# A change to a kernel

A Trainium2 kernel in raw Bass. Each change is traced through the code before it is run; then its result is given, and at the end why.

## The inputs

From the reference program:

~~~python
kernel_name = 'mk_recurrent_d1_jaxref_r8_0f5f28'
~~~

The reference program's inputs, by name, type and shape:

~~~text
L0_attn_hidden_states: float32 [2, 1024, 512]
L0_attn_Wqkv: float32 [1536, 512]
L0_attn_q_ln_w: float32 [512]
L0_attn_q_ln_b: float32 [512]
L0_attn_k_ln_w: float32 [512]
L0_attn_k_ln_b: float32 [512]
L0_attn_Wout: float32 [512, 512]
L0_ffn_gate_w: int32 [512, 1792]
L0_ffn_gate_z: int32 [4, 1792]
L0_ffn_gate_s: float32 [4, 1792]
L0_ffn_up_w: int32 [512, 1792]
L0_ffn_up_z: int32 [4, 1792]
L0_ffn_up_s: float32 [4, 1792]
L0_ffn_down_w: int32 [1792, 512]
L0_ffn_down_z: int32 [14, 512]
L0_ffn_down_s: float32 [14, 512]
~~~

## The kernel

This version passes the check below. Parts that the changes do not touch are left out, as marked.

~~~python
from contextlib import ExitStack
import concourse.bass as bass
from concourse import mybir
F32 = mybir.dt.float32
F32R = mybir.dt.float32r
BF16 = mybir.dt.bfloat16
I32 = mybir.dt.int32
ALU = mybir.AluOpType
ACT = mybir.ActivationFunctionType
AX = mybir.AxisListType
P = 128
BATCH, SEQ, D = 2, 1024, 512
HEADS, HD = 32, 16
INNER = 1792
TOK = BATCH * SEQ
TILES = TOK // P
KT = D // P
IT = INNER // P
GH = 4
GROUPS = HEADS // GH
NG = BATCH * GROUPS
QT = SEQ // P
VW = HD + 1
# ... lines 24 to 28 left out
SCALE = HD ** -0.5
ROWS_MAX = 108
ROWS = 111
# ... lines 32 to 37 stand in the diff
        def sem(name):
            return ctx.enter_context(nc.semaphore(name))
        def sb_in(c):
            return lambda name, shape, dt: c.enter_context(nc.sbuf_tensor(name, shape, dt))
        sb = sb_in(ctx)
        bank = [ctx.enter_context(nc.psum_tensor(f"bank{n}", [P, 512], F32)) for n in range(4)]
        pair = [ctx.enter_context(nc.psum_tensor(f"pair{n}", [P, 2, 512], F32)) for n in range(2)]
        wo_hi = sb("wo_hi", [P, KT, D], F32R)
        wo_lo = sb("wo_lo", [P, KT, D], F32R)
        ident = sb("ident", [P, P], F32)
        identb = sb("identb", [P, P], BF16)
# ... lines 49 to 57 stand in the diff
        def as_slot(t, **sizes):
            flat = t[:, :, :].rearrange("p k s -> p (k s)").bitcast(BF16)
# ... lines 60 to 66 stand in the diff
            raw_out = sa("raw_out", [P, KT, D], F32)
            wq_hi = sa("wq_hi", [P, KT, 3 * D], F32R)
            wq_lo = sa("wq_lo", [P, KT, 3 * D], F32R)
            lnb = sa("lnb", [P, 4, D], F32)
# ... lines 71 to 81 left out
            mvq = sa("mvq", [P, 2, 2], F32)
            vex = sa("vex", [P, 3], F32)
# ... lines 84 to 90 stand in the diff
            ks.append(sbb("ks1", [P, GH, SEQ], BF16))
# ... lines 92 to 105 stand in the diff
            xc_lo = sc("xc_lo", [P, KT, 512], F32R)
            ws_hi = [sc(f"ws_hi{n}", [P, 3, 512], F32R) for n in range(2)]
            ws_lo = [sc(f"ws_lo{n}", [P, 3, 512], F32R) for n in range(2)]
            h_hi = [sc(f"h_hi{n}", [P, 512], F32R) for n in range(2)]
# ... lines 110 to 115 stand in the diff
        stk_in = [[sem(f"stk_in{n}_{b}") for b in range(2)] for n in range(2)]
        LOADS = (16 * 15, 16 * 14)
        def load(sp, i, s, b):
            cols = slice(b * 512, (b + 1) * 512)
            p0 = (i % 2) * 64
            for r, both in enumerate(((0, 0), (1, 0), (2, 0), (0, 1), (1, 1), (0, 2))):
                rows = slice(r * HD, (r + 1) * HD)
                src = stk[:, bass.ds(i // GROUPS, 1), bass.ds(p0, 64), bass.ds((i % GROUPS) // 2, 1), :, :]
                for a, dst in enumerate((qs[s][rows, b, :, :], ks[s][rows, :, cols])):
                    part = src[a].rearrange("a (j c) k w s -> w c (a j) (k s)", j=GH)[both[a]]
                    sp.dma_start(dst, part[:, :, cols]).then_inc(stk_in[s][b], 16)
            g = i % GROUPS
            sp.dma_start(qs[s][96:ROWS_MAX, b, :, :], qrows[bass.ds(g, 1), :, :, cols].rearrange("a p j s -> (a p) j s"))\
              .then_inc(stk_in[s][b], 16)
            sp.dma_start(ks[s][96:ROWS, :, cols], krows[bass.ds(g, 1), :, :, cols].rearrange("a p j s -> (a p) j s"))\
              .then_inc(stk_in[s][b], 16)
# ... lines 132 to 165 stand in the diff
        parts_of_plan = (spread(LATE[HEAD:], 0, OWN_END), spread(EARLY[:LATER_KEYS], OWN_END - 1, LOW_AT),
# ... lines 167 to 175 stand in the diff
        HEAD_ORDER = EARLY + LATE[:HEAD]
        PREP = len(HEAD_ORDER)
        number = ({x: n for n, x in enumerate(order)}, {x: n for n, x in enumerate(own)})
        def at(x, last):
            return number[last is True][x]
        def ring_bank(x, last):
            return b_m[(PREP + at(x, last)) % 3]
# ... lines 183 to 207 stand in the diff
        setup_done = sem("setup_done")
        whi_done, wlo_done = sem("whi_done"), sem("wlo_done")
        x_stat, x_mv, x_var, x_rstd, xn_done = sem("x_stat"), sem("x_mv"), sem("x_var"), sem("x_rstd"), sem("xn_done")
        xt_ps, xhi_done, xlo_done = sem("xt_ps"), sem("xhi_done"), sem("xlo_done")
        proj_v, proj_q, proj_k = sem("proj_v"), sem("proj_q"), sem("proj_k")
        v_copy, v_clip, v_out = sem("v_copy"), sem("v_clip"), [sem(f"v_out{u}") for u in range(2)]
        qk_clip, qk_stat, qk_mv, qk_mid = sem("qk_clip"), sem("qk_stat"), sem("qk_mv"), sem("qk_mid")
        qk_var, qk_rstd, qk_ln = sem("qk_var"), sem("qk_rstd"), sem("qk_ln")
# ... lines 216 to 232 left out
        with nc.Block() as block:
            @block.sync
            def _(sp):
# ... lines 236 to 244 left out
                def body(c, s, q, first, last):
                    if last:
                        for n in range(2):
                            sp.wait_ge(v_out[n], 8 * QT)
                            sp.wait_ge(part_out[n], 8 * QT)
                        for b in (1, 0):
                            load(sp, 0, 0, b)
                    for u in range(2):
                        t = 2 * c + u
                        if not last:
# ... lines 255 to 261 stand in the diff
                        sp.dma_start(vscr[t // QT, t % QT], vst[:, u, :, :].rearrange("p (g h) w -> p g (h w)", g=GROUPS))\
                          .then_inc(v_out[u], 16)
# ... lines 264 to 375 left out
            def _(dve):
# ... lines 377 to 444 left out
                def body(c, s, q, first, last):
                    for u in range(2):
# ... lines 447 to 473 left out
                        aggr(t, 0)
                        if prev:
# ... lines 476 to 486 stand in the diff
                for a in range(2):
                    rescale(t, a)
                for n in range(FILL_A, FILL_B):
                    take(dve, EARLY[n], b_m[n % 3], n)
                for a in range(2):
# ... lines 492 to 498 stand in the diff
                    pe.wait_ge(xn_done, t + 1)
                    if not (isinstance(t, int) and t < 1):
                        pe.wait_ge(xlo_done, t)
                    for kt in range(KT):
                        mm = pe.transpose(b_xt[:, kt * P:(kt + 1) * P], xn[:, kt * P:(kt + 1) * P], ident[:, :])
                    mm.then_inc(xt_ps, 1)
# ... lines 505 to 534 left out
                            qk_trans(t - 1)
                        project(t, u, 1, b_k, proj_k, (qk_clip, 2 * t))
# ... lines 537 to 542 stand in the diff
                    if n < 3:
# ... lines 544 to 546 left out
                    score(pe, 0, pc, b_m[n % 3], n)
# ... lines 548 to 567 stand in the diff
                    body(2 * ip + s, s, ip, None)
            for s in range(2):
                body(NG - 2 + s, s, NG // 2 - 1, s == 1)
        with nc.Block() as block:
            @block.sync
            def _(sp):
                def half_job(jj):
                    if not (isinstance(jj, int) and jj == 0):
                        sp.wait_ge(z_mul, jj)
                    sp.dma_start(zst[:, :].bitcast(I32), z_all[bass.ds(jj, 1), :].to_broadcast([P, HALF])).then_inc(z_in, 16)
# ... lines 578 to 584 stand in the diff
                def body(i, s, ip, last):
# ... lines 586 to 589 left out
                    else:
# ... lines 591 to 620 stand in the diff
                    pool.wait_ge(z_conv, jj + 1)
                    apart(pool, "pool")
                    pool.tensor_tensor(w, w, zst[:, :], ALU.subtract).then_inc(z_sub, 1)
# ... lines 624 to 640 stand in the diff
            @block.scalar
            def _(act):
                def send_d(s, b, done):
                    act.dma_start(qs[s][ROWS_MAX:ROWS, b, :, :].rearrange("a j (t c) -> a (j t) c", c=P), dt_sb[b][:, :])\
                       .then_inc(done, 16)
                def send_d1(s, count, n):
                    act.wait_ge(s_full[0], count)
                    act.activation(dt_sb[1][:, :], pair[0][0:48, 0, 0:P // 2].bitcast(BF16), ACT.Copy).then_inc(d_copied, 1)
                    act.wait_ge(d_copied, n)
                    send_d(s, 1, d1_in)
                def exps(i, e, p, last):
# ... lines 652 to 654 left out
                    act.activation(pr[e % 3][:, 2 * p:2 * p + 2, 0:w], pair[p][:, :, 0:w], ACT.Exp, scale=SCALE)\
# ... lines 656 to 661 stand in the diff
                    act.wait_ge(z_in, 48 * jj + 48)
# ... lines 663 to 682 left out
                        convert(3 * ip + 1)
# ... lines 684 to 714 stand in the diff
                def body(i, s, ip, last):
                    for h in range(PLACES):
                        ring(i, plan[h], last)
# ... lines 718 to 720 left out
            def _(pe):
                def ring(i, s, work, last=None):
# ... lines 723 to 738 stand in the diff
                def slot0_free(i, e, last):
                    if e == D1_AT + 1 and not last:
# ... lines 741 to 743 left out
                def second(i, s, e, p):
# ... lines 745 to 752 left out
                    mm.then_inc(s_full[p], 1)
                def pv(i, s, e):
                    qb, kt, c0 = STEPS[e]
                    pe.wait_ge(exp_done, 2 * NSTEP * i + 2 * e + 2)
                    if kt == 0:
                        pe.wait_ge(ot_done, EXTRA + 2 * i + 1 - qb)
                    for j in range(GH):
                        mm = pe.matmul(b_o[32 * j:32 * j + VW, c0:512], vs[s][:, kt, j * VW:(j + 1) * VW],
# ... lines 761 to 776 stand in the diff
                            pe.wait_ge(d1_in, 16 * i + 16)
# ... lines 778 to 800 left out
        def w_cols(n, it):
            rows = w_f[:, n * KT * INNER:(n + 1) * KT * INNER].rearrange("p (k c) -> p k c", k=KT)
# ... lines 803 to 809 stand in the diff
            sem("gu_done"), sem("silu_done"), sem("h_mul"), sem("hh_done"), sem("hl_done"), sem("down_done"))
        y_sum, y_silu, y_mul, y_add = sem("y_sum"), sem("y_silu"), sem("y_mul"), sem("y_add")
# ... lines 812 to 818 stand in the diff
            body(NB - 1, True)
        with nc.Block() as block:
            @block.sync
            def _(sp):
                def slot_used(b, u):
# ... lines 824 to 829 stand in the diff
                    if not last:
# ... lines 831 to 833 left out
                    for u in range(4):
                        if last:
                            sp.wait_ge(*((y_add, u // 2 + 1) if u % 2 else (xuse_p, C_P + 4 * b + u // 2 + 1)))
                        else:
                            sp.wait_ge(xuse_p, C_P + 4 * b + u + 1)
                        sp.dma_start(out_t[4 * b + u], s_sb[:, u, :]).then_inc(o_stored[u], 16)
                blocks(sp, body)
                for n in range(4):
# ... lines 842 to 848 stand in the diff
                    return pool.tensor_tensor(dst, src, hi.bitcast(F32), ALU.subtract)
                def w_gu(b, it):
                    s = it % 2
                    pool.wait_ge(wg_hi, IT * b + it + 1)
                    for n in range(2):
                        mm = low(ws_lo[s][:, n, :].rearrange("p (k c) -> p k c", k=KT), w_cols(n, it),
                                 ws_hi[s][:, n, :].rearrange("p (k c) -> p k c", k=KT))
                    mm.then_inc(wg_lo, 1)
# ... lines 857 to 863 left out
                def body(b, last):
# ... lines 865 to 873 left out
                    for u in range(4):
# ... lines 875 to 878 left out
                        pool.tensor_tensor(s_sb[:, u, :], s_sb[:, u, :], xin_c[:, u, :], ALU.add).then_inc(xuse_p, 1)
                blocks(pool, body)
            @block.scalar
# ... lines 882 to 895 stand in the diff
                def copy_s(b, u):
                    act.wait_ge(s_proj, 4 * b + u + 1)
                    act.wait_ge(o_stored[u], 16 * b + 16)
                    copy(s_sb[:, u, :], y[u][:, :]).then_inc(s_cp, 1)
                def w_gu(b, it):
                    for n in range(2):
                        mm = copy(ws_hi[it % 2][:, n, :].rearrange("p (k c) -> p k c", k=KT), w_cols(n, it))
                    mm.then_inc(wg_hi, 1)
                def w_d(b, it):
                    if it > 1 or (it == 0 and not isinstance(b, int)):
                        act.wait_ge(down_done, IT * b + it - 1)
                    copy(ws_hi[it % 2][:, 2, :], w_down(it)).then_inc(wd_hi, 1)
# ... lines 908 to 928 stand in the diff
                        act.activation(sg[it % 2][:, :], pair[it % 2][:, 0, :], ACT.Silu).then_inc(silu_done, 1)
                        if it + 2 < IT:
                            w_gu(b, it + 2)
                        elif it + 2 == IT and not last:
                            w_gu(b + 1, 0)
                        act.wait_ge(h_mul, IT * b + it + 1)
# ... lines 935 to 946 stand in the diff
                        if u < 3:
# ... lines 948 to 952 left out
                        act.activation(sg[u % 2][:, :], y[u][:, :], ACT.Silu).then_inc(y_silu, 1)
                blocks(act, body)
            @block.vector
            def _(dve):
                def norm(b, u, loaded):
                    t = 4 * b + u
                    dve.wait_ge(xc_in[u], loaded)
                    if u > 1:
# ... lines 961 to 969 stand in the diff
                    cols = slice(u * P, (u + 1) * P)
                    dve.tensor_tensor(xc_lo[:, :, cols], pair[u // 2][:, u % 2, :].rearrange("p (k c) -> p k c", k=KT),
                                      xc_hi[:, :, cols].bitcast(F32), ALU.subtract).then_inc(xc_l, 1)
                for u in range(4):
# ... lines 974 to 988 stand in the diff
                    if not last:
                        for u in range(4):
                            lo_x(b + 1, u)
                    for u in range(4):
                        dve.wait_ge(y_silu, C_YS + 4 * b + u + 1)
                        dve.tensor_tensor(s_sb[:, u, :], sg[u % 2][:, :], s_sb[:, u, :], ALU.mult).then_inc(y_mul, 1)
                        if last and u % 2:
                            dve.wait_ge(y_mul, 4 * b + u + 1)
                            dve.wait_ge(xc_in[u], 32 * b + 32)
                            dve.tensor_tensor(s_sb[:, u, :], s_sb[:, u, :], xin_c[:, u, :], ALU.add).then_inc(y_add, 1)
# ... lines 999 to 1013 stand in the diff
                        pe.wait_ge(h_mul, IT * b - 1 + u // 2)
                    for k in range(KT):
                        mm = pe.transpose(pair[u // 2][:, u % 2, k * P:(k + 1) * P], xnc[:, u % 2, k * P:(k + 1) * P], ident[:, :])
                    mm.then_inc(xc_tr, 1)
# ... lines 1018 to 1035 stand in the diff
                        for k in range(KT):
                            cols = slice(k * P, (k + 1) * P)
                            for n, (l, r) in enumerate(terms(ws_hi[s][:, g, cols], ws_lo[s][:, g, cols], xc_hi[:, k, :], xc_lo[:, k, :])):
                                mm = pe.matmul(pair[s][:, g, :], l, r, start=(k == 0 and n == 0), stop=(k == KT - 1 and n == 2))
                    mm.then_inc(gu_done, 1)
                def down(b, it):
# ... lines 1042 to 1045 left out
                    pe.wait_ge(hl_done, C_HL + IT * b + it + 1)
                    for t in range(4):
                        cols = slice(t * P, (t + 1) * P)
                        for n, (l, r) in enumerate(terms(h_hi[s][:, cols], h_lo[s][:, cols], ws_hi[s][:, 2, :], ws_lo[s][:, 2, :])):
                            mm = pe.matmul(y[t][:, :], l, r, start=(it == 0 and n == 0), stop=(it == IT - 1 and n == 2))
                        if it == IT - 1 and t < 3:
                            mm.then_inc(y_sum, 1)
                    mm.then_inc(down_done, 1)
# ... lines 1054 to 1068 stand in the diff
                        elif not last:
                            for u in range(4):
# ... lines 1071 to 1081 left out
    tri = np.zeros((P, 512), np.float32)
    tri[:, 512 - P:] = np.where(np.arange(P)[None, :] <= np.arange(P)[:, None], 0.0, -1e30)
    behind = np.where(np.arange(P)[:, None] > np.arange(P)[None, :], -1e30, 0.0).astype(np.float32)
# ... lines 1085 to 1094 left out
        for i, part in enumerate((h[n], mid[n], low[n])):
# ... lines 1096 to 1135 left out
~~~

## The check

Each version is built for the chip and then run in the instruction-level simulator with its race detector on. The run must end, and the outputs must be finite and agree with the reference within bounds. A version can fail by a data race, a semaphore race, a deadlock, NaN or inf, wrong values, a read of memory that it has not written, or a refusal by the build. The simulator fills memory that was never written with NaN and refuses most reads of bytes that still belong to an earlier tile.

## Change 1, to the kernel above

~~~diff
--- before.py
+++ after.py
@@ -32,6 +32,7 @@
 def build(nc, x, wproj, lnw, w_all, z_all, s_all, ident_in, identb_in, tri_in, behind_in, qrows, krows, out):
     stk = nc.dram_tensor("stk", [2, BATCH, P, KT, 3, SEQ], BF16).ap()
     vscr = nc.dram_tensor("vscr", [BATCH, QT, P, GROUPS, GH * VW], F32).ap()
+    oscr = nc.dram_tensor("oscr", [TOK // 512, GROUPS, P, 512], F32).ap()
     x_t = x.rearrange("b (t p) d -> (b t) p d", p=P)
     out_t = out.rearrange("b (t p) d -> (b t) p d", p=P)
     with ExitStack() as ctx:
@@ -49,9 +50,11 @@
         xmean = sb("xmean", [P, TILES], F32)
         xrstd = sb("xrstd", [P, TILES], F32)
         sg0 = sb("sg0", [P, 512], F32)
-        tri = sg0
-        mx0 = sb("mx0", [P, GH, 4], F32)
-        mx1 = sb("mx1", [P, 2, GH, 4], F32)
+        behind = sb("behind", [P, P], BF16)
+        mx0 = sb("mx0", [P, 2, 4, GH], F32)
+        mx1 = sb("mx1", [P, 3, 4, GH], F32)
+        dneg0 = sb("dneg0", [P, 16], F32)
+        dneg1 = sb("dneg1", [P, 16], F32)
         s_sb = sb("s_sb", [P, 4, 512], F32)
         xin_c = sb("xin_c", [P, 4, D], F32)
         oin_v = sb("oin_v", [P, QT * GH * VW], F32)
@@ -60,7 +63,6 @@
             return flat.rearrange("p (b j s) -> p b j s", j=GH, **sizes)
         qs, ks = [as_slot(s_sb, b=2)], [as_slot(xin_c, b=1)[:, 0]]
         vs = [oin_v[:, :].rearrange("p (t w) -> p t w", t=QT)]
-        oin = oin_v[:, 0:D]
         with ExitStack() as ca:
             sa = sb_in(ca)
             raw_qkv = sa("raw_qkv", [P, KT, 3 * D], F32)
@@ -84,7 +86,8 @@
             rsq = sa("rsq", [P, 2], F32)
             mhalf = sa("mhalf", [P, 1], F32)
         w_f = sb("w_f", [P, JOBS * INNER], F32)
-        o_sb = sb("o_sb", [P, NG, QT, GH * HD], F32)
+        num_c = sb("num_c", [P, KT, 512], F32)
+        den_c = sb("den_c", [P, KT, 512], F32)
         with ExitStack() as cb:
             sbb = sb_in(cb)
             qs.append(sbb("qs1", [P, 2, GH, 512], BF16))
@@ -92,14 +95,11 @@
             vs.append(sbb("vs1", [P, QT, GH * VW], F32))
             pr = [sbb(f"pr{n}", [P, GH, 512], F32) for n in range(3)]
             ot = sbb("ot", [P, 512], F32)
-            behind = sbb("behind", [P, P], BF16)
             zst = sbb("zst", [P, HALF], F32)
             sst = sbb("sst", [P, HALF], F32)
-            dneg = sbb("dneg", [P, 16], F32)
             dres = sbb("dres", [P, 16], F32)
             d3 = sbb("d3", [P, 3, 16], BF16)
             dt_sb = [sbb(f"dt{n}", [48, P], BF16) for n in range(2)]
-            rec = sbb("rec", [P, 2, 4, GH], F32)
         with ExitStack() as cc:
             sc = sb_in(cc)
             xc_hi = sc("xc_hi", [P, KT, 512], F32R)
@@ -110,6 +110,8 @@
             h_lo = [sc(f"h_lo{n}", [P, 512], F32R) for n in range(2)]
             sg = [sg0, sc("sg1", [P, 512], F32)]
             xnc = sc("xnc", [P, 2, D], F32)
+            oc_hi = sc("oc_hi", [P, KT, 512], F32R)
+            oc_lo = sc("oc_lo", [P, KT, 512], F32R)
         passed = {kind: sem(f"passed_{kind}") for kind in ("pool", "dve", "pe", "sp")}
         def apart(eng, kind):
             eng.sem_inc(passed[kind], 1)
@@ -132,34 +134,41 @@
             if b == 0:
                 sp.dma_start(vs[s][:, :, :], vscr[i // GROUPS, :, :, g, :].rearrange("t p w -> p t w"))\
                   .then_inc(stk_in[s][b], 16)
-        m_full, m_free, mx1_done, tri_done = sem("m_full"), sem("m_free"), sem("mx1_done"), sem("tri_done")
+        m_full, m_free, mx_set = sem("m_full"), sem("m_free"), sem("mx_set")
+        neg0_done, neg1_done, behind_in_sb = sem("neg0_done"), sem("neg1_done"), sem("behind_in_sb")
         b_m, b_o = bank[0:3], bank[3]
         STEPS = [(qb, kt, max(0, (kt - 4 * qb) * P)) for qb in (1, 0) for kt in range(4 * qb + 4)]
         NSTEP = len(STEPS)
         FIRST = 8
         diag = [kt >= 4 * qb for qb, kt, _ in STEPS]
-        def pieces(tiles):
-            return [(qt, j, k0, min(512, (qt + 1) * P - k0))
-                    for qt in tiles for j in range(GH) for k0 in range(0, (qt + 1) * P, 512)]
-        EARLY = sorted(pieces(range(4, 8)), key=lambda pc: -pc[2])
-        LATE = pieces(range(4))
-        HEAD = 8
-        LATER_KEYS = len(EARLY) // 2
+        def pieces(qt):
+            out = [(qt, qt * P, P, 0, GH)]
+            for k0 in range(0, qt * P, 512):
+                w = min(512, qt * P - k0)
+                n = 1 if w > 256 else 512 // w
+                out += [(qt, k0, w, j0, n) for j0 in range(0, GH, n)]
+            return out
+        def columns(pc):
+            return pc[2] * pc[4] * (2 if pc[1] == pc[0] * P else 1)
+        EARLY = sorted(sum((pieces(qt) for qt in range(4, 8)), []), key=lambda pc: pc[1] == 0)
+        LATE = sum((pieces(qt) for qt in range(4)), [])
+        HEAD = 5
+        LATER_KEYS = sum(pc[1] > 0 for pc in EARLY)
         PLACES = 3 * NSTEP
         OWN_END = 8
         LOW_AT = 15
         EARLY_END = 28
-        TAIL = 6
-        BEFORE = 4
-        D0_AT, D1_AT, O1_AT = 5, 10, 9
+        TAIL = 2
+        BEFORE = 1
+        D0_AT, D1_AT = 5, 10
         JOB_AT = 6
         def spread(lot, lo, hi):
             width = [w for e in range(NSTEP) for w in (512 - STEPS[e][2], 512 - STEPS[e][2], 512 - STEPS[e - 1][2])]
-            total, work = sum(width[lo:hi]), sum(pc[3] + 60 for pc in lot)
+            total, work = sum(width[lo:hi]), sum(columns(pc) + 60 for pc in lot)
             out, at, passed = {h: [] for h in range(PLACES)}, 0, 0
             for h in range(lo, hi):
                 passed += width[h]
-                while at < len(lot) and (h == hi - 1 or sum(pc[3] + 60 for pc in lot[:at]) < work * passed / total):
+                while at < len(lot) and (h == hi - 1 or sum(columns(pc) + 60 for pc in lot[:at]) < work * passed / total):
                     out[h].append(lot[at])
                     at += 1
             return out
@@ -167,9 +176,8 @@
                          spread(EARLY[LATER_KEYS:], LOW_AT, EARLY_END), spread(LATE[:HEAD - TAIL], EARLY_END, PLACES))
         plan = {h: sum((part[h] for part in parts_of_plan), []) for h in range(PLACES)}
         plan[3 * D0_AT + 2].append("D0")
-        plan[3 * O1_AT + 2].append("O1")
-        tail = LATE[HEAD - TAIL:HEAD] + ["O0"]
-        own = [x for h in range(PLACES) for x in plan[h] if x in LATE[HEAD:] or isinstance(x, str)] + ["O0"]
+        tail = LATE[HEAD - TAIL:HEAD]
+        own = [x for h in range(PLACES) for x in plan[h] if x in LATE[HEAD:] or isinstance(x, str)]
         order = [x for h in range(PLACES) for x in plan[h]] + tail
         RING = len(order)
         assert RING % 3 == 0
@@ -183,25 +191,30 @@
         def base(i):
             return PREP + RING * i
         def take(dve, pc, b, n):
-            qt, j, k0, w = pc
-            src = b[:, 0:w]
-            dst = mx0[:, j, qt:qt + 1] if qt < 4 else mx1[:, k0 // 512, j, qt - 4:qt - 3]
+            qt, k0, w, j0, n_heads = pc
+            part = (2 if qt > 3 else 1) if k0 == qt * P else k0 // 512
+            dst = (mx0[:, part, qt, j0:j0 + n_heads] if qt < 4 else mx1[:, part, qt - 4, j0:j0 + n_heads])
             dve.wait_ge(m_full, n + 1)
-            if k0 + w == (qt + 1) * P:
-                apart(dve, "dve")
-                dve.tensor_tensor_reduce(out=src, in0=src, in1=tri[:, 512 - w:512], scale=1.0,
-                                         scalar=-3.0e38, op0=ALU.add, op1=ALU.max, accum_out=dst).then_inc(m_free, 1)
-            else:
-                dve.tensor_reduce(dst, src, AX.X, ALU.max).then_inc(m_free, 1)
+            dve.tensor_reduce(dst, b[:, 0:n_heads * w].rearrange("p (j c) -> p j c", c=w), AX.X, ALU.max).then_inc(m_free, 1)
         def score(pe, s, pc, b, n):
-            qt, j, k0, w = pc
+            qt, k0, w, j0, n_heads = pc
             if not (isinstance(n, int) and n < 3):
                 pe.wait_ge(m_free, n - 2)
-            pe.matmul(b[:, 0:w], qs[s][0:ROWS_MAX, qt // 4, j, (qt % 4) * P:(qt % 4 + 1) * P],
-                      ks[s][0:ROWS_MAX, j, k0:k0 + w], start=True, stop=True).then_inc(m_full, 1)
-        def over_halves(dve, n):
+            mask = k0 == qt * P
+            if mask:
+                pe.matmul(b[:, :], behind[:, :], identb[:, :].unsqueeze(1).to_broadcast([P, GH, P]), start=True, stop=False)
+            for j in range(n_heads):
+                mm = pe.matmul(b[:, j * w:(j + 1) * w], qs[s][0:ROWS_MAX, qt // 4, j0 + j, (qt % 4) * P:(qt % 4 + 1) * P],
+                               ks[s][0:ROWS_MAX, j0 + j, k0:k0 + w], start=not mask, stop=not mask or j == n_heads - 1)
+            mm.then_inc(m_full, 1)
+        def negate0(dve, n):
             dve.wait_ge(m_free, n)
-            dve.tensor_tensor(mx1[:, 0, :, :], mx1[:, 0, :, :], mx1[:, 1, :, :], ALU.max).then_inc(mx1_done, 1)
+            dve.tensor_reduce(dneg0[:, :].rearrange("p (j t) -> p j t", j=GH), mx0[:, :, :, :].rearrange("p c t j -> p j t c"),
+                              AX.X, ALU.max, negate=True).then_inc(neg0_done, 1)
+        def negate1(dve, n):
+            dve.wait_ge(m_free, n)
+            dve.tensor_reduce(dneg1[:, :].rearrange("p (j t) -> p j t", j=GH), mx1[:, :, :, :].rearrange("p c t j -> p j t c"),
+                              AX.X, ALU.max, negate=True).then_inc(neg1_done, 1)
         raw_in, x_in = [sem(f"raw_in{kt}") for kt in range(KT)], [sem(f"x_in{u}") for u in range(2)]
         cst_in, lnw_in, wo_in = sem("cst_in"), sem("lnw_in"), sem("wo_in")
         wo_hi_done, wo_lo_done = sem("wo_hi_done"), sem("wo_lo_done")
@@ -255,7 +268,7 @@
                             sp.wait_ge(xn_done, t + 1)
                             sp.dma_start(xin[:, u, :], x_t[t + 2]).then_inc(x_in[u], 16)
                         if first and u == 1:
-                            sp.dma_start(tri[:, :], tri_in).then_inc(tri_done, 16)
+                            sp.dma_start(behind[:, :], behind_in).then_inc(behind_in_sb, 16)
                             sp.dma_start(raw_out[:, :, :], wproj[:, :, 3 * D:].rearrange("k p c -> p k c"))\
                               .then_inc(wo_in, 16)
                         sp.wait_ge(v_clip, t + 1)
@@ -476,11 +489,13 @@
                             residual(t - 1, 1 - u, 1, s if u == 1 else 1 - s)
                 tile_pairs(dve, body)
                 t = TILES - 1
-                dve.wait_ge(tri_done, 16)
+                dve.memset(mx0[:, :, :, :], -3.0e38).then_inc(mx_set, 1)
+                dve.memset(mx1[:, :, :, :], -3.0e38).then_inc(mx_set, 1)
                 clip(t, 1)
                 stats(t, 1)
                 center(t, 0)
                 aggr(t, 1)
+                dve.wait_ge(mx_set, 2)
                 for n in range(FILL_A):
                     take(dve, EARLY[n], b_m[n % 3], n)
                 center(t, 1)
@@ -492,7 +507,7 @@
                     residual(t, 1, a, 1)
                 for n in range(FILL_B, len(EARLY)):
                     take(dve, EARLY[n], b_m[n % 3], n)
-                over_halves(dve, len(EARLY))
+                negate1(dve, len(EARLY))
             @block.tensor
             def _(pe):
                 def x_trans(t):
@@ -537,6 +552,7 @@
                 tile_pairs(pe, body)
                 for n, pc in enumerate(EARLY):
                     if n == 0:
+                        pe.wait_ge(behind_in_sb, 16)
                         pe.wait_ge(stk_in[0][1], LOADS[1])
                     if n == LATER_KEYS:
                         pe.wait_ge(stk_in[0][0], LOADS[0])
@@ -548,20 +564,27 @@
         xc_in, xuse_d, xuse_p = [sem(f"xc_in{n}") for n in range(4)], sem("xuse_d"), sem("xuse_p")
         def load_x(sp, b, u):
             sp.dma_start(xin_c[:, u, :], x_t[4 * b + u]).then_inc(xc_in[u], 16)
-        mask_in = sem("mask_in")
         s_full = [sem(f"s_full{n}") for n in range(2)]
         exp_done, pv_done = sem("exp_done"), sem("pv_done")
         d_chain, d_copied, d0_in, d1_in = sem("d_chain"), sem("d_copied"), sem("d0_in"), sem("d1_in")
-        ot_done, rec_done, o_clear = sem("ot_done"), sem("rec_done"), sem("o_clear")
+        ot_done, o_clear, ot_out, on_in = sem("ot_done"), sem("o_clear"), sem("ot_out"), sem("on_in")
         z_in, z_conv, z_sub, z_mul = sem("z_in"), sem("z_conv"), sem("z_sub"), sem("z_mul")
         USES = (NSTEP + 1, NSTEP)
         D1_USE = D1_AT + 1
         EXTRA = 1
         PV0 = 3
+        CH = 4
+        OT0 = 16
         def full(i, e, p, last):
             return USES[p] * i + e + 1 + (1 + (e > D1_AT and not last) if p == 0 else 0)
         def full_d1(i):
             return USES[0] * i + D1_USE + 2
+        def load_on(sp, b):
+            for n, g in enumerate(range(GROUPS)):
+                rows = slice((g % 2) * 64, (g % 2) * 64 + 64)
+                src = oscr[bass.ds(b, 1), g, :, :].rearrange("a (j r) s -> (a j) r s", j=GH)
+                sp.dma_start(num_c[rows, g // 2, :], src[:, 0:HD, :]).then_inc(on_in, 16)
+                sp.dma_start(den_c[rows, g // 2, :], src[:, HD:HD + 1, :].to_broadcast([GH, HD, 512])).then_inc(on_in, 16)
         def groups(eng, body):
             with eng.Fori(0, NG // 2 - 1) as ip:
                 for s in range(2):
@@ -578,7 +601,11 @@
                     sp.dma_start(sst[:, :], s_all[bass.ds(jj, 1), :].to_broadcast([P, HALF])).then_inc(z_in, 16)
                     sp.dma_start(w_f[:, bass.ds(jj * HALF, HALF)].bitcast(I32), w_all[bass.ds(jj, 1)].rearrange("a p c -> (a p) c"))\
                       .then_inc(z_in, 16)
-                sp.dma_start(behind[:, :], behind_in).then_inc(mask_in, 16)
+                def store_o(i, k):
+                    sp.wait_ge(ot_done, EXTRA + 2 * i + k + 1)
+                    apart(sp, "sp")
+                    dst = oscr[bass.ds(2 * (i // GROUPS) + 1 - k, 1), bass.ds(i % GROUPS, 1), :, :]
+                    sp.dma_start(dst.rearrange("a b p s -> (a b p) s"), ot[:, :]).then_inc(ot_out, 16)
                 for b in (1, 0):
                     load(sp, 1, 1, b)
                 half_job(0)
@@ -591,30 +618,34 @@
                         sp.wait_ge(pv_done, PV0 + NSTEP * i)
                         for u in range(4):
                             load_x(sp, 0, u)
+                        sp.wait_ge(ot_out, OT0 + 16 * 2 * GROUPS)
+                        load_on(sp, 0)
                     if last is None:
                         sp.wait_ge(pv_done, PV0 + NSTEP * i + FIRST)
                         apart(sp, "sp")
                         load(sp, i + 2, s, 1)
+                    store_o(i, 0)
+                    if last is None:
                         sp.wait_ge(pv_done, PV0 + NSTEP * i + NSTEP)
                         apart(sp, "sp")
                         load(sp, i + 2, s, 0)
+                    store_o(i, 1)
                 groups(sp, body)
+                sp.wait_ge(ot_out, OT0 + 16 * 2 * NG)
             @block.gpsimd
             def _(pool):
                 pool.sem_inc(ot_done, EXTRA)
                 pool.sem_inc(pv_done, PV0)
-                def chain(mx, n):
-                    apart(pool, "pool")
-                    pool.tensor_scalar(dneg[:, :], mx.rearrange("p j t -> p (j t)"), -1.0, None, ALU.mult).then_inc(d_chain, 1)
-                    pool.wait_ge(d_chain, 5 * n + 1)
+                pool.sem_inc(ot_out, OT0)
+                def chain(dneg, n):
                     apart(pool, "pool")
                     pool.tensor_copy(d3[:, 0, :], dneg[:, :]).then_inc(d_chain, 1)
-                    pool.wait_ge(d_chain, 5 * n + 2)
+                    pool.wait_ge(d_chain, CH * n + 1)
                     pool.tensor_tensor(dres[:, :], dneg[:, :], d3[:, 0, :], ALU.subtract).then_inc(d_chain, 1)
-                    pool.wait_ge(d_chain, 5 * n + 3)
+                    pool.wait_ge(d_chain, CH * n + 2)
                     apart(pool, "pool")
                     pool.tensor_copy(d3[:, 1, :], dres[:, :]).then_inc(d_chain, 1)
-                    pool.wait_ge(d_chain, 5 * n + 4)
+                    pool.wait_ge(d_chain, CH * n + 3)
                     pool.tensor_tensor(d3[:, 2, :], dres[:, :], d3[:, 1, :], ALU.subtract).then_inc(d_chain, 1)
                 def job(jj):
                     w = w_f[:, bass.ds(jj * HALF, HALF)]
@@ -624,17 +655,17 @@
                     pool.wait_ge(z_sub, jj + 1)
                     apart(pool, "pool")
                     pool.tensor_tensor(w, w, sst[:, :], ALU.mult).then_inc(z_mul, 1)
-                pool.wait_ge(mx1_done, 1)
-                chain(mx1[:, 0, :, :], 0)
+                pool.wait_ge(neg1_done, 1)
+                chain(dneg1, 0)
                 def body(i, s, ip, last):
-                    pool.wait_ge(m_free, base(i) + at(LATE[-1], last) + 1)
+                    pool.wait_ge(neg0_done, i + 1)
                     pool.wait_ge(s_full[0], USES[0] * i + 1)
-                    chain(mx0[:, :, :], 2 * i + 1)
+                    chain(dneg0, 2 * i + 1)
                     job(3 * ip + (0, 2)[s])
                     if not last:
-                        pool.wait_ge(mx1_done, i + 2)
+                        pool.wait_ge(neg1_done, i + 2)
                         pool.wait_ge(m_full, base(i) + at("D0", last) + 1)
-                        chain(mx1[:, 0, :, :], 2 * i + 2)
+                        chain(dneg1, 2 * i + 2)
                     if s == 0:
                         job(3 * ip + 1)
                 groups(pool, body)
@@ -656,6 +687,7 @@
                        .then_inc(exp_done, 1)
                 def copy_o(i, k):
                     act.wait_ge(pv_done, PV0 + NSTEP * i + (FIRST, NSTEP)[k])
+                    act.wait_ge(ot_out, OT0 + 16 * (2 * i + k))
                     act.activation(ot[:, :], b_o[:, :], ACT.Copy).then_inc(ot_done, 1)
                 def convert(jj):
                     w = w_f[:, bass.ds(jj * HALF, HALF)]
@@ -684,31 +716,20 @@
                 groups(act, body)
             @block.vector
             def _(dve):
-                def normalise(i, k, last):
-                    work, qb = ("O1", "O0")[k], 1 - k
-                    dve.wait_ge(m_full, base(i) + at(work, last) + 1)
-                    src = ring_bank(work, last)[:, :].rearrange("p (t j w) -> p t j w", t=4, j=GH)
-                    dve.reciprocal(rec[:, k, :, :], src[:, :, :, HD]).then_inc(rec_done, 1)
-                    dve.wait_ge(rec_done, 2 * i + k + 1)
-                    dst = o_sb[:, bass.ds(i, 1), 4 * qb:4 * qb + 4, :].rearrange("p a t (j d) -> p (a t) j d", j=GH)
-                    dve.tensor_tensor(dst, src[:, :, :, 0:HD], rec[:, k, :, :].unsqueeze(3).to_broadcast([P, 4, GH, HD]),
-                                      ALU.mult).then_inc(m_free, 1)
                 def ring(i, work, last=None):
                     for x in work:
                         if x == "D0":
                             dve.wait_ge(m_full, base(i) + at(x, last) + 1)
                             apart(dve, "dve")
                             dve.tensor_copy(dt_sb[0][:, :], ring_bank(x, last)[0:48, 0:P // 2].bitcast(BF16)).then_inc(m_free, 1)
-                        elif isinstance(x, str):
-                            normalise(i, int(x == "O0"), last)
                         elif x in LATE[HEAD:] or not last:
-                            if x == EARLY[0]:
-                                dve.wait_ge(d_chain, 10 * i + 1)
-                            if x == LATE[0]:
-                                dve.wait_ge(d_chain, 10 * i + 6)
                             take(dve, x, ring_bank(x, last), base(i) + at(x, last))
                             if x == EARLY[-1]:
-                                over_halves(dve, base(i) + at(x, last) + 1)
+                                dve.wait_ge(d_chain, 2 * CH * i + CH)
+                                negate1(dve, base(i) + at(x, last) + 1)
+                            if x == LATE[-1]:
+                                dve.wait_ge(d_chain, 2 * CH * i + CH)
+                                negate0(dve, base(i) + at(x, last) + 1)
                 dve.memset(b_o[:, :], 0.0).then_inc(o_clear, 1)
                 for n in range(len(EARLY), PREP):
                     take(dve, HEAD_ORDER[n], b_m[n % 3], n)
@@ -723,16 +744,13 @@
                     for x in work:
                         if isinstance(x, str):
                             pe.wait_ge(m_free, base(i) + at(x, last) - 2)
-                            if x == "D0":
-                                trans_d(2 * i + 1, ring_bank(x, last), m_full)
-                            else:
-                                trans_o(i, int(x == "O0"), ring_bank(x, last))
+                            trans_d(2 * i + 1, ring_bank(x, last), m_full)
                         elif x in LATE[HEAD:]:
                             score(pe, s, x, ring_bank(x, last), base(i) + at(x, last))
                         elif not last:
                             score(pe, 1 - s, x, ring_bank(x, last), base(i) + at(x, last))
                 def trans_d(n, to, done):
-                    pe.wait_ge(d_chain, 5 * n + 5)
+                    pe.wait_ge(d_chain, CH * n + CH)
                     apart(pe, "pe")
                     pe.transpose(to[0:48, 0:P // 2].bitcast(BF16), d3[:, :, :].rearrange("p a b -> p (a b)"), identb[:, :])\
                       .then_inc(done, 1)
@@ -761,16 +779,10 @@
                                        pr[e % 3][:, j, 0:512 - c0], start=(kt == 0), stop=(kt == 4 * qb + 3),
                                        tile_position=(0, 32 * j))
                     mm.then_inc(pv_done, 1)
-                def trans_o(i, k, to):
-                    pe.wait_ge(ot_done, EXTRA + 2 * i + k + 1)
-                    for t in range(4):
-                        mm = pe.transpose(to[:, t * P:(t + 1) * P], ot[:, t * P:(t + 1) * P], ident[:, :])
-                    mm.then_inc(m_full, 1)
                 for n in range(len(EARLY), PREP):
                     score(pe, 0, HEAD_ORDER[n], b_m[n % 3], n)
                 trans_d(0, pair[0][:, 0, :], s_full[0])
                 pe.wait_ge(o_clear, 1)
-                pe.wait_ge(mask_in, 16)
                 def body(i, s, ip, last):
                     for e in range(NSTEP):
                         if e == 0:
@@ -803,7 +815,7 @@
             return rows[:, :, it * P:(it + 1) * P]
         def w_down(it):
             return w_f[:, 2 * KT * INNER + it * D:2 * KT * INNER + (it + 1) * D]
-        o_in, o_tr, o_hi, o_lo, s_proj, s_cp = sem("o_in"), sem("o_tr"), sem("o_hi"), sem("o_lo"), sem("s_proj"), sem("s_cp")
+        o_rec, o_div, o_hi, o_lo, s_proj, s_cp = sem("o_rec"), sem("o_div"), sem("o_hi"), sem("o_lo"), sem("s_proj"), sem("s_cp")
         xc_tr, xc_h, xc_l = sem("xc_tr"), sem("xc_h"), sem("xc_l")
         wg_hi, wg_lo, wd_hi, wd_lo = sem("wg_hi"), sem("wg_lo"), sem("wd_hi"), sem("wd_lo")
         gu_done, silu_done, h_mul, hh_done, hl_done, down_done = (
@@ -812,7 +824,9 @@
         o_stored = [sem(f"o_stored{n}") for n in range(4)]
         y = bank
         NB = TOK // 512
-        C_P, C_OTR, C_YS, C_HL, C_ST = 4, 1, 4, 2, 16
+        C_P, C_YS, C_HL, C_ST = 4, 4, 2, 16
+        ON = 16 * 2 * GROUPS
+        ON_AT = 4
         def blocks(eng, body):
             with eng.Fori(0, NB - 1) as b:
                 body(b, False)
@@ -824,6 +838,10 @@
                     sp.wait_ge(xuse_p, 4 * b + u + 1)
                     sp.wait_ge(xuse_d, 4 * b + u + 1)
                 def body(b, last):
+                    if not last:
+                        sp.wait_ge(o_div, KT * (b + 1))
+                        apart(sp, "sp")
+                        load_on(sp, b + 1)
                     for u in range(4):
                         slot_used(b, u)
                         load_x(sp, b if last else b + 1, u)
@@ -842,7 +860,7 @@
                     sp.wait_ge(o_stored[n], C_ST + 4 * TILES)
             @block.gpsimd
             def _(pool):
-                for s_, n in ((xuse_p, C_P), (o_tr, C_OTR), (y_silu, C_YS), (hl_done, C_HL),
+                for s_, n in ((xuse_p, C_P), (y_silu, C_YS), (hl_done, C_HL),
                               *((o_stored[n], C_ST) for n in range(4))):
                     pool.sem_inc(s_, n)
                 def low(dst, src, hi):
@@ -882,14 +900,11 @@
             def _(act):
                 def copy(dst, src):
                     return act.activation(dst, src, ACT.Copy)
-                def load_o(b, u):
-                    act.wait_ge(o_tr, 4 * b + u + 1)
-                    t = 4 * b + u
-                    src = o_sb[:, bass.ds((t // QT) * GROUPS, GROUPS), bass.ds(t % QT, 1), :]
-                    copy(oin[:, :].rearrange("p (g a w) -> p g a w", g=GROUPS, a=1), src).then_inc(o_in, 1)
-                def hi_o(b, u):
-                    act.wait_ge(o_tr, C_OTR + 4 * b + u + 1)
-                    copy(h_hi[u % 2][:, :], pair[1][:, u % 2, :]).then_inc(o_hi, 1)
+                def hi_o(b, k):
+                    act.wait_ge(o_div, KT * b + k + 1)
+                    if not isinstance(b, int) or b > 0:
+                        act.wait_ge(s_proj, 4 * b)
+                    copy(oc_hi[:, k, :], num_c[:, k, :]).then_inc(o_hi, 1)
                 def hi_x(b, u):
                     act.wait_ge(xc_tr, 4 * b + u + 1)
                     copy(xc_hi[:, :, u * P:(u + 1) * P], pair[u // 2][:, u % 2, :].rearrange("p (k c) -> p k c", k=KT)).then_inc(xc_h, 1)
@@ -908,21 +923,13 @@
                 w_gu(0, 0)
                 for u in range(4):
                     hi_x(0, u)
-                load_o(0, 0)
                 w_gu(0, 1)
+                for k in range(KT):
+                    hi_o(0, k)
                 w_d(0, 0)
                 def body(b, last):
-                    load_o(b, 1)
-                    hi_o(b, 0)
-                    load_o(b, 2)
-                    hi_o(b, 1)
-                    copy_s(b, 0)
-                    load_o(b, 3)
-                    hi_o(b, 2)
-                    copy_s(b, 1)
-                    hi_o(b, 3)
-                    copy_s(b, 2)
-                    copy_s(b, 3)
+                    for u in range(4):
+                        copy_s(b, u)
                     for it in range(IT):
                         act.wait_ge(gu_done, IT * b + it + 1)
                         act.wait_ge(hl_done, IT * b + it + 1)
@@ -935,12 +942,13 @@
                         if it > 1:
                             act.wait_ge(down_done, IT * b + it - 1)
                         copy(h_hi[it % 2][:, :], sg[it % 2][:, :]).then_inc(hh_done, 1)
+                        if ON_AT < it <= ON_AT + KT and not last:
+                            hi_o(b + 1, it - ON_AT - 1)
                         if it + 1 < IT:
                             w_d(b, it + 1)
                         elif not last:
                             for u in range(4):
                                 hi_x(b + 1, u)
-                            load_o(b + 1, 0)
                             w_gu(b + 1, 1)
                             w_d(b + 1, 0)
                     for u in range(4):
@@ -961,9 +969,15 @@
                         dve.wait_ge(xc_tr, 4 * b + u - 1)
                     dve.tensor_scalar(xnc[:, u % 2, :], xin_c[:, u, :], xmean[:, bass.ds(t, 1)], xrstd[:, bass.ds(t, 1)],
                                       ALU.subtract, ALU.mult).then_inc(xuse_d, 1)
-                def lo_o(b, u):
-                    dve.wait_ge(o_hi, 4 * b + u + 1)
-                    dve.tensor_tensor(h_lo[u % 2][:, :], pair[1][:, u % 2, :], h_hi[u % 2][:, :].bitcast(F32), ALU.subtract)\
+                def divide(b, k):
+                    if k == 0:
+                        dve.wait_ge(on_in, ON * (b + 1))
+                    dve.reciprocal(den_c[:, k, :], den_c[:, k, :]).then_inc(o_rec, 1)
+                    dve.wait_ge(o_rec, KT * b + k + 1)
+                    dve.tensor_tensor(num_c[:, k, :], num_c[:, k, :], den_c[:, k, :], ALU.mult).then_inc(o_div, 1)
+                def lo_o(b, k):
+                    dve.wait_ge(o_hi, KT * b + k + 1)
+                    dve.tensor_tensor(oc_lo[:, k, :], num_c[:, k, :], oc_hi[:, k, :].bitcast(F32), ALU.subtract)\
                        .then_inc(o_lo, 1)
                 def lo_x(b, u):
                     dve.wait_ge(xc_h, 4 * b + u + 1)
@@ -974,15 +988,21 @@
                     norm(0, u, 16)
                 for u in range(4):
                     lo_x(0, u)
+                for k in range(KT):
+                    divide(0, k)
+                for k in range(KT):
+                    lo_o(0, k)
                 def body(b, last):
-                    for u in range(4):
-                        lo_o(b, u)
                     for it in range(IT):
                         s = it % 2
                         dve.wait_ge(silu_done, IT * b + it + 1)
                         dve.tensor_tensor(sg[s][:, :], pair[s][:, 1, :], sg[s][:, :], ALU.mult).then_inc(h_mul, 1)
                         dve.wait_ge(hh_done, IT * b + it + 1)
                         dve.tensor_tensor(h_lo[s][:, :], sg[s][:, :], h_hi[s][:, :].bitcast(F32), ALU.subtract).then_inc(hl_done, 1)
+                        if ON_AT <= it < ON_AT + KT and not last:
+                            divide(b + 1, it - ON_AT)
+                        if ON_AT + 2 <= it < ON_AT + 2 + KT and not last:
+                            lo_o(b + 1, it - ON_AT - 2)
                         if it >= IT - 2 and not last:
                             for u in range(2 * (it - IT + 2), 2 * (it - IT + 3)):
                                 norm(b + 1, u, 32 * b + 32)
@@ -999,15 +1019,6 @@
                 blocks(dve, body)
             @block.tensor
             def _(pe):
-                def trans_o(b, u):
-                    if u == 0:
-                        pe.wait_ge(xc_l, 4 * b + 4)
-                    pe.wait_ge(o_in, 4 * b + u + 1)
-                    if u > 1:
-                        pe.wait_ge(o_lo, 4 * b + u - 1)
-                    for k in range(KT):
-                        mm = pe.transpose(pair[1][:, u % 2, k * P:(k + 1) * P], oin[:, k * P:(k + 1) * P], ident[:, :])
-                    mm.then_inc(o_tr, 1)
                 def trans_x(b, u):
                     pe.wait_ge(xuse_d, 4 * b + u + 1)
                     if not isinstance(b, int) and u % 2 == 0:
@@ -1018,18 +1029,19 @@
                 def terms(l_hi, l_lo, r_hi, r_lo):
                     return (l_lo, r_hi), (l_hi, r_lo), (l_hi, r_hi)
                 def s_project(b, u):
-                    pe.wait_ge(o_lo, 4 * b + u + 1)
+                    if u == 0:
+                        pe.wait_ge(o_lo, KT * b + KT)
                     pe.wait_ge(y_silu, 4 * b + u + 1)
                     for k in range(KT):
-                        cols = slice(k * P, (k + 1) * P)
-                        for n, (l, r) in enumerate(terms(h_hi[u % 2][:, cols], h_lo[u % 2][:, cols], wo_hi[:, k, :], wo_lo[:, k, :])):
+                        cols = slice(u * P, (u + 1) * P)
+                        for n, (l, r) in enumerate(terms(oc_hi[:, k, cols], oc_lo[:, k, cols], wo_hi[:, k, :], wo_lo[:, k, :])):
                             mm = pe.matmul(y[u][:, :], l, r, start=(k == 0 and n == 0), stop=(k == KT - 1 and n == 2))
                     mm.then_inc(s_proj, 1)
                 def gate_up(b, it):
                     s = it % 2
                     pe.wait_ge(wg_lo, IT * b + it + 1)
-                    if it == 1:
-                        pe.wait_ge(o_lo, 4 * b + 4)
+                    if it == 0:
+                        pe.wait_ge(xc_l, 4 * b + 4)
                     elif it > 1:
                         pe.wait_ge(h_mul, IT * b + it - 1)
                     for g in range(2):
@@ -1054,15 +1066,9 @@
                 for u in range(4):
                     trans_x(0, u)
                 def body(b, last):
-                    trans_o(b, 0)
                     gate_up(b, 0)
-                    trans_o(b, 1)
-                    s_project(b, 0)
-                    trans_o(b, 2)
-                    s_project(b, 1)
-                    trans_o(b, 3)
-                    s_project(b, 2)
-                    s_project(b, 3)
+                    for u in range(4):
+                        s_project(b, u)
                     for it in range(IT):
                         if it + 1 < IT:
                             gate_up(b, it + 1)
~~~

### Trace

1. Hunks in order.
   - DRAM scratch `oscr` [4, 8, 128, 512] is added.
   - `tri`, `oin`, `o_sb`, `rec` and `dneg` go. `behind`, `mx0` [P,2,4,GH], `mx1` [P,3,4,GH], `dneg0/1`, `num_c`, `den_c` (SBUF) and `oc_hi/lo` in scope cc come in.
   - `pieces`, `take`, `score` and the ring constants are rewritten. `negate0/1` replace `over_halves`.
   - Phase A: `behind` is loaded on sp, the maxima are memset, and a pe wait on `behind_in_sb` is added.
   - Phase B: `store_o`, `load_on` and `ot_out` appear; the chain length goes from 5 to 4; the O0/O1 ring work goes.
   - Phase C: `divide`, `hi_o`, `lo_o` and `s_project` work on transposed tiles; `trans_o` and `load_o` go.

2. Space. `o_sb` held 16·8·64·4 = 32768 B per partition. `num_c` and `den_c` take 8192 B each, so 16 KiB is freed in the common area. `behind` adds 256 B, and `mx0`, `mx1`, `dneg0/1` grow it by about 256 B. Scope cc gains 16 KiB. Phase A keeps its own tensors in ca, which closes before `w_f`. The net is near zero for cc, the common part falls for cb, and ca gains under 1 KiB. The full total cannot be formed, since lines are left out.

3. Piece counts. qt=4: one diagonal; k0=0, w=512, n=1 gives four; total 5. qt=5: diagonal, k0=0 four, k0=512 w=128, n=4, one; total 6. qt=6: w=256, n=2, two; total 7. qt=7: w=384, n=1, four; total 9. EARLY is 27. LATE: qt=0 gives 1; qt=1 (w=128, n=4) 2; qt=2 (w=256, n=2) 3; qt=3 (w=384, n=1) 5; total 11. EARLY with k0=0 numbers 16, so `LATER_KEYS` = 27−16 = 11, matching the sort. HEAD=5, so PREP=32. The ring holds 27+11+"D0" = 39, divisible by 3. The printed assert holds.

4. Does `LATE[:HEAD-TAIL]` with `tail` cover the ring? 3 + 2 = 5, with LATE[5:] as own, 6 places. qt=3 has five pieces at LATE[6:11], and LATE[5] is qt=2's last. `own` for the last group has 6+1 = 7 entries; only `at(..., True)` uses it. `take` of EARLY and LATE[:HEAD] is skipped there. Equality checks such as `x in LATE[HEAD:]` compare tuples or strings safely.

5. Does a piece's max target match? `take` puts qt=7, k0=512, w=384 in part 1 and k0=0 in part 0; the diagonal k0=896 goes to part 2. For qt=4, k0=512 is diagonal, part 2, and part 1 keeps the memset −3e38. For qt=5, k0=512 ≠ 640, part 1. For qt<4, k0=0 with qt>0 is part 0, and the diagonal is part 1; qt=0 has k0=0 = qt·P, so part 1, and part 0 keeps −3e38. Every slot is written. The dneg order is (j t), with `mx` viewed as p j t c and reduced over c. This matches the old `mx.rearrange("p j t -> p (j t)")`.

6. Mask matmul: `behind` as lhsT [k, m] and identb as rhs give out[m, n] = behind[n, m] repeated per head. `behind` is −1e30 where row > column, so key n > query m is masked. That is causal. Then four matmuls with start=False accumulate into disjoint column ranges whose bits the first set; `stop` is true on the last. Without the mask, each head's matmul has start=True in the same bank on disjoint columns. The Trainium skill's PSUM page says `first_mm` clears bits over the bank and not data; each such group is a single matmul, so nothing later accumulates and the data stays. The bf16 mask beside bf16 qs/ks is consistent.

7. Was `behind` loaded before pe reads it? `behind_in_sb` is raised by the phase A load under `first and u == 1`, and pe waits for 16 before the first EARLY piece. `identb` was already in use by transposes; its load and setup lines are left out. In phase A does pe observe `identb`? Only `ident` use is printed, but both are presumably loaded under `cst_in`, unseen.

8. Memset ordering: `mx_set` reaches 2 before the first `take` on dve. The maxima are read by `negate0` after group 0's LATE[-1]. `negate1` waits `m_free` = 27.

9. WAR on dneg: `negate1` in body i waits `d_chain` ≥ 8i+4. Chain 0 ends at 4, chain 2i ends at 8i+4; chain 2i's readers of `dneg1` are done. `negate0` in body i waits the same 8i+4. The previous reader of `dneg0` is chain 2(i−1)+1 = 2i−1, ending at 8i. Covered. `mx0` overwritten by HEAD pieces of group i+1: dve wrote `neg0_done` reading mx0 earlier in its own queue. Does LATE[-1] precede them? LATE[HEAD:] lies in places 0 to 8, LATE[:3] from place 28. The queue order is right. EARLY of the next group begins at place OWN_END−1 = 7, and `negate1` was issued in the previous body.

10. Same-engine RAW: `negate0` waits `m_free` ≥ base+at+1, which counts its final take, and all earlier takes on dve precede. HEAD pieces taken in the previous body precede it too. For the last group, base(15)+at(own) continues the count: base is PREP+39·15, and the ring in group 14 ended there.

11. d3 reuse: pool chain 2i+1 first writes d3 after `s_full[0]` ≥ 13i+1 (the d0 transposes of chain 2i preceded), an unchanged wait. Pool chain 2i+2 waits `m_full` of "D0", which transposed chain 2i+1. `apart` before `dres` vanishes nowhere. `chain`'s step 2 of old is now step 1. The new first write reads dneg after `neg1_done`/`neg0_done`.

12. Does the ring deadlock? "D0" stands at place 17; `trans_d(2i+1)` needs the pool chain, which needs `neg0_done` i+1, issued at place ≤8. D0 needs `m_free` −2, fine. `negate1` for i at EARLY[-1], place <28, waits `d_chain` 8i+4, the previous chain, already done. Pool's chain 2i+2 waits `neg1_done` i+2 (one from phase A plus i+1) and the job between; the jobs depend on act's `convert`, unchanged.

13. `store_o`: `ot_done` ≥ 1+2i+k+1, then a DMA of `ot` to `oscr[2(i//8)+1−k, i%8]`. qb=1 comes first (k=0), giving block 2·batch+1. `copy_o` waits `ot_out` ≥ 16+16(2i+k), so the store of use 2i+k−1 is through (OT0 preset by pool). For 2i+k=0 it waits 16, the preset. The preset mixes with DMA increments on one semaphore: can 16 be met by a different increment? No store can fire before the first `ot_done` from act, which needs the preset. The later waits count all prior stores; only one is in flight. sp raises pv waits: `store_o(i,0)` precedes the wait NSTEP, and act's copy happens at FIRST, no cycle. The next load for s waits the same pv events as before.

14. `pv` waits `ot_done` ≥ 1+2i+1−qb at kt==0: qb=1 gives 1+2i, the preceding copies. Unchanged. Partitions in `b_o`: rows 32j to 32j+17, the others memset 0. `ot` is fully written.

15. `load_on(sp,0)` happens when? Its wait is `ot_out` ≥ 16+16·16 = 272: groups 0 to 7 stored. It stands beside the `load_x(sp,0,u)` in a branch whose condition is left out, with `pv_done` of body i; that branch is in a late body, where groups 0 to 7 are stored. Source rows: (a j) with r=32; rows 0..15 are numerators, row 16 the sum. `num_c[rows 64·(g%2).., g//2]`: destination [64,512] against a source [4,16,512]; matching shapes by product is what `load` does not show either. In `load`, the source is "w c (a j) (k s)" sliced. The DMA here has dims [64,512] and [(4),16,512]: `a=1`, j=4, so "(a j) r s" stays three-dimensional. Does the builder accept unequal shapes?

16. `.to_broadcast([GH, HD, 512])` on [4,1,512] is also three-dimensional. The printed passing lines have `dma_start(qs..., flattened)`, and the `vscr` store reshapes to equal ranks. `send_d` gives "a (j t) c" [3, 16, 128] against `dt_sb` [48, 128], and runs in the passing code: unequal shapes with equal counts are legal there. Question closed.

17. Feature order: partition 64(g%2)+16j+d in chunk g//2 is feature 64g+16j+d = 128·(g//2)+…, the order `wo_hi[:, k, :]` expects. `on_in` per block: 16 DMAs ·16 = 256 = ON. Block b's `divide` waits 256(b+1). Batch 1 blocks 2 and 3 are stored by phase B's end, `ot_out` final 16+512.

18. Phase C reuse: `load_on(b+1)` waits `o_div` 4(b+1), with `apart`, which shows all four divides done. Yet `num_c` of block b is still read by act's `hi_o(b)` and dve's `lo_o(b)`. Is that ordered? For b=0, sp's body begins after divides (0,0..3), while `lo_o(0,k)` on dve follows and `hi_o(0,k)` runs on act. `load_on(1)` would overwrite `num_c` while `lo_o(0, k)` still reads it. `apart` does not decide: it does only `sem_inc(passed[kind], 1)`, and it names only the engine itself. No printed wait on `o_hi` or `o_lo` stands in sp before `load_on`.

19. For middle b the same: `divide(b+1, 3)` is at it=7, `lo_o(b+1,3)` at it=9; but sp's body b+1 waits `o_div` 4(b+2), which is met at it=7 of body b+1. Recheck: sp's body b waits 4(b+1), i.e. block b's divides, then loads b+1. So after `divide(b,3)` at it=7 of body b−1, sp starts the overwrite when it reaches body b, which is after the stores of body b−1 are issued, waiting `xuse_p` late; `lo_o(b,3)` at it=9 is long done. For b=0 no such wait precedes it in sp's phase C queue.

20. `oc_hi` rewritten by `hi_o(b+1)` waits `s_proj` 4(b+1), fine. `oc_lo` follows `o_hi`. `gate_up(b,0)` now waits `xc_l`, whose old wait was in `trans_o`. For pair[1], `gate_up(b,1)` follows `xc_l` on the same queue.

21. Forecast. In the first block, sp's `load_on(sp, 1)` is released by the fourth `o_div`, while act's last `hi_o(0,3)` and dve's four `lo_o(0,k)` of `num_c` begin only from that point. DMA writes against these reads have no order in the printed lines. Values might be late enough to survive, but a race detector sees it: a data race on `num_c`.

Verdict before the run: it fails with a data race (chance of passing: 13 in 100).

### Result

The version failed with a data race.

~~~text
RaceCondition: Single-core race (core 0)
WRITE(num_c) without proper synchronization with prior op READ(num_c) which is DVE instruction #956, but this WRITE is only synchronized with DVE instructions through #955. The current op is SDMA packets on HWDGE queue of SP (qSPDynamicHW) engines 0,1,2,3 (#629 on engine 0).
Prior Instruction I-6559 : DVE TensorTensor wait:S[o_hi]>=1 out=[dt.float32r@oc_lo_set:[[2048, 128], [1, 512]]] in=[dt.float32@num_c_set:[[2048, 128], [1, 512]], dt.float32@oc_hi_set:[[2048, 128], [1, 512]]] op=AluOpType.subtract  update:S[o_lo]++1
Current Instruction I-5685 :  SP DMACopy out=[dt.float32@num_c_set:[[2048, 64], [1, 1], [1, 512]], R64[SP_bcreg0_lo:SP_bcreg0_hi]] in=[dt.float32@oscr_set:R[SP_tmp_5683][[16384, 4], [512, 16], [1, 512]], R64[SP_bcreg0_lo:SP_bcreg0_hi]] queue=qSPDynamicHW mode=Copy oob_is_err=True cce_op=AluOpType.bypass single_packet=False ant_dge_precooked=False  update:S[on_in]+=16
~~~

## Trying a fix

Step 18 found it: the write into `num_c` is a DMA of `load_on(sp, 1)`, and `DVE instruction #956`, waiting `S[o_hi]>=1`, is `lo_o(0, 0)`. The repair must wait for the readers; `o_lo` covers `hi_o` too, since every `lo_o` waits for `o_hi`.

~~~diff
--- before.py
+++ after.py
@@ -840,5 +840,5 @@
                 def body(b, last):
                     if not last:
-                        sp.wait_ge(o_div, KT * (b + 1))
+                        sp.wait_ge(o_lo, KT * (b + 1))
                         apart(sp, "sp")
                         load_on(sp, b + 1)
~~~

The fourth `lo_o(b, k)` follows all divides and all ScalarE copies of block b, so both `num_c` and `den_c` are free. No cycle appears: block 0 is split before the loop, and `lo_o(b + 1, 3)` needs only the load issued in body b. Later `o_lo` increments depend on that load, hence on this wait. The remaining risk is a second fault further on in the rewritten third phase, or values outside the bounds. Chance of passing: 83 in 100.

The patched version passed the check.

The pass confirms that counting `o_lo` orders the reload after both readers of `num_c`; the patched version was not run on a chip. It cures the fault and gives up only the overlap of block 1's load with block 0's split. The forecast's "needs only the load issued in body b" is false: `lo_o(b + 1, 3)` also waits for `o_hi`, and through `hi_o(b + 1, k)` for `s_proj`. Neither depends on SP's body b + 1.

## Why change 1 failed

Before the change no DMA refilled the operand here: Act's `load_o` rewrote `oin` only after waiting for `o_tr`, the count of its last reader. The Trainium skill's architecture page says engines synchronize only through semaphores, so `o_div`, raised by the multiply that writes `num_c`, does not order the reads of `num_c` that come after it. On a chip too these bytes are unordered, and block 0 could be computed from block 1's numerators.

The trace in hindsight. The trace's forecast was right. Step 18 decided it, and step 21 placed the race in block 0, as the message does.

Step 9 is false in "lies in places 0 to 8": `spread(LATE[HEAD:], 0, OWN_END)` uses `range(0, 8)`, places 0 to 7. Step 19 is false in "met at it=7 of body b+1": `divide(b + 1, it - ON_AT)` makes `o_div` 4(b+2) at it = 7 of body b; its recheck puts this right. Step 11 is false in "the d0 transposes of chain 2i": chain 2i takes `dneg1`, and `send_d1` copies its transpose in `pair[0]` into `dt_sb[1]`, so these are the d1 transposes; the ordering argument is unaffected. Step 14's "32j to 32j+17" is one row too long: `VW` is 17, so the rows end at 32j+16.

Steps 7 ("presumably loaded") and 15 rest on left-out lines, as does step 19's safety for later blocks, through Pool's unseen waits before `xuse_p`. The build settles step 15's doubt about shapes, as step 16 concluded, and the patched version's pass settles the remaining doubts of steps 7 and 15 for the simulator only. It does not settle step 19's, since the `o_lo` wait orders the later blocks' reloads too.

To carry over. When a change reloads a buffer that is transformed in place, check that the reload is ordered after the last reader of the result, on every engine, and not only after the transform; trace the first trip apart, where there may be no earlier wait on that queue to help.
